# Selective state-space block followed by a routed top-2 mixture of experts

A Trainium2 kernel in raw Bass, and a series of changes to it. Each change is traced through the code, then its result is given.

The kernel runs eight blocks of 512 positions through a state-space scan with sixteen states, and sends each position to two of eight experts. For each block and state, ACT exponentiates, DVE scans and multiplies, and PE accumulates; the scan's input is scaled by ACT and transposed by PE into PSUM banks for the steps in `BY_PE`, and written by Pool for those in `BY_POOL`. In block 0 `step0(k)` on ACT, DVE and PE also carries the convolution for blocks 1 and 2, the routing and the first softplus steps, while Pool sorts positions into slots and prepares block 1. Apart from PE's pull-ahead of weight loads, every engine is an in-order queue, and counted semaphores such as `h_rdy`, `p_rdy`, `dbu_rdy`, `u_rdy` and `x_half` are what order one engine after another. Banks and small buffers such as `dbu`, `dbuT` and `h_sb` are reused in turn.

## The kernel

This version passes the check below. Parts that the changes do not touch are left out, as marked.

~~~python
import numpy as np
import concourse.bass as bass
from concourse import mybir
from contextlib import ExitStack
FP32 = mybir.dt.float32
FP16 = mybir.dt.float16
ALU = mybir.AluOpType
ACT = mybir.ActivationFunctionType
AX = mybir.AxisListType
def build(nc, x, norm_w, w_in, conv_w, conv_b, x_proj, dt_proj, dt_b, a_log, d_par, w_out,
          w_router, w_gu, w_dn, ident, rank8, before, tri, lanes, lanes16, xn_rows, y_slots, b_rows, out):
    P = 128
    NB, T, H = 8, 512, 128
    HW = H + 2
    TT = T // P
    NT = NB * TT
    NH = 2
    C = NH * P
    S = 16
    K = conv_w.shape[0]
    R = dt_proj.shape[0]
    E, F = w_gu.shape[0], w_gu.shape[2] // 2
    NF = 3
    FS = F // NF
    FW = F - (NF - 1) * FS
    FN = [FS] * (NF - 1) + [FW]
    NJ = 72
    assert NJ * P >= 2 * NT * P + E * (P - 1)
    CH = 4
    NXS = 5
    NW = 4
    ND = 3
    TURNED, SKIPPED0 = 11, (7, 8)
    LN_EPS = 1e-5
    RMS_EPS = float(np.finfo(np.float32).eps)
    ST_ROOT, ST_NORM = 6, 13
    XH_HEAD = 24
    NG8, NSLOT = 8, 2
    MAGIC = 12582912.0
    ctx = ExitStack()
    with ctx:
        def sb(name, shape, dt=FP32):
            return ctx.enter_context(nc.sbuf_tensor(name, shape, dt))
        def sem(name):
            return ctx.enter_context(nc.semaphore(name))
# ... lines 46 to 153 left out
        bank = [ctx.enter_context(nc.psum_tensor(f"bank{i}", [P, 512], FP32)) for i in range(8)]
        DBU = bank[0:2]
        XD = bank[5]
        HT = [bank[2 + q][:, :].rearrange("p (a c) -> p a c", a=2) for q in range(2)]
        YB = bank[2:4]
        FB = bank[4:6]
        GB, UB = bank[6], bank[7]
        DAB2, DAB3 = (bank[0], bank[1]), (bank[0], bank[1], bank[5])
        XHB, LGB, MAP = bank[6], bank[7], bank[6]
# ... lines 163 to 170 left out
                   dut_mm dut_rdy yb_mm g_rdy o_mm o_rdy o_out""".split()
        s = {k: sem(k) for k in names}
        def wait(eng, name, val):
            if val > 0:
                eng.wait_ge(s[name], val)
        SLOTS = [(1, k) for k in range(4, S)] + [(b, k) for b in (2, 3, 4) for k in range(S)] + [(5, k) for k in range(12)]
        assert len(SLOTS) == NJ
        TILE = {b * S + k: j for j, (b, k) in enumerate(SLOTS)}
        def tile(g):
            return TILE.get(g)
        HOT_STEP = {12: (0, 1), 13: (2, 3), 14: (4, 5), 15: (6, 7)}
        MAP_STEP = {13: (0, 1), 14: (2, 3), 15: (4, 5)}
        LOGITS_AT = {0: (3,), 3: (4,), 4: (5,), 6: (6, 7)}
        LATE_ROWS = {1: (24, 28), 4: (28, 32)}
        def b_turn(k):
            return {0: 4, 1: 5, 3: 6, 5: 7}.get(k)
        BY_PE = [k for k in range(1, S)] + [6 * S + k for k in (3, 5, 6, 7, 8, 9, 10, 11, 12, 13, 14, 15)] + [7 * S + k for k in range(2, S)]
        BY_POOL = [n for n in range(S, NB * S) if n not in BY_PE]
        IN_SBUF = [0] + BY_PE[:-(S - 2)] + [7 * S + 1] + BY_PE[-(S - 2):]
        def turned_before(n):
            return sum(m < n for m in BY_PE)
        def pooled_before(n):
            return sum(m < n for m in BY_POOL)
        def da_of(n):
            return da[IN_SBUF.index(n) % ND]
        SUMMED = [5, 0, 1, 2, 6, 7]
        ADDED = [(b, c) for b in SUMMED for c in range(2)] + [(3, 0), (4, 0), (3, 1), (4, 1)]
        EACH = {5: [0] * 14 + [1, 2],
                6: [1, 2, 2, 1, 2, 2, 2, 2, 2, 2, 2, 2, 2, 2, 2, 1],
                7: [2, 2, 3, 2, 2, 3, 2, 2, 3, 2, 3, 2, 2, 2, 0, 0]}
        SUM_AT = {6 * S + 7: [(5, 0)], 6 * S + 9: [(5, 1)], 6 * S + 12: [(0, 0)], 6 * S + 13: [(0, 1)], 6 * S + 14: [(1, 0), (1, 1)],
                  7 * S + 6: [(2, 0)], 7 * S + 7: [(2, 1)], 7 * S + 8: [(6, 0)], 7 * S + 9: [(6, 1)]}
        COMBINE_AT = {6 * S + 14: 0, 6 * S + 15: 1, 7 * S + 8: 2}
# ... lines 204 to 209 left out
        SKIPPED = {6: (1, 2), 7: (2, 4)}
        ROWS_AT = {b: 1 if b == 6 else 0 for b in range(NB - 1)}
        STEPS_AT = {b: (4, 6) if b == 6 else (2, 3) for b in range(NB - 1)}
        LOG_AT = {b: 10 if b == 6 else 9 for b in range(NB - 1)}
        SKIP_AT, CONV0, TANH0, UNIT0 = 9, (6, 7), 8, 9
        PROJECT_AT = {b: 11 if b > 5 else 10 for b in range(1, NB)}
        COLS_AT = {5: 14, 6: 14}
        RAISE_AT, CORRECT_AT = ([{b: at[b == 6] for b in range(1, NB - 1)} for at in (((4, 5), (5, 7)), ((7, 8), (9, 10)))])
        DELTA_AT, SCALE_AT = ([{b: at[b == 6] for b in range(1, NB - 1)} for at in (((10, 11), (11, 12)), ((12, 13), (12, 13)))])
        def z_step(b):
            return {13: 1, 15: 0} if b == 0 else {7: 1, 11: 0} if b == 6 else {4: 1, 6: 0}
# ... lines 221 to 236 left out
        FIRST, REST = 16 * 3, 16 * 11
        XP = ((0, 4), (4, 12), (12, 22), (22, 32))
        @block.sync
        def _(sp):
# ... lines 241 to 248 left out
            def rows_kept(i):
                sp.wait_ge(s["xn_w"], (i + 1) * NT // 2)
                sp.wait_ge(s["wt_set"], 2)
                n = NT // 2
# ... lines 253 to 257 left out
            def weights(j):
                wait(sp, "dn_mm", j - NW + 1)
                i = j % NW
                e = sp.value_load(texp[0:1, bass.ds(j, 1)], min_val=0, max_val=E - 1)
                sp.dma_start(wgu_sb[i][:, :], w_gu[bass.ds(e, 1), :, :].rearrange("a p f -> p (a f)")).then_inc(s[f"w_in{i}"], 16)
                sp.dma_start(wd_sb[i][:, :, :].rearrange("p c h -> p (c h)"),
                             w_dn[bass.ds(e, 1), :, :].rearrange("a p f -> p (a f)")).then_inc(s[f"w_in{i}"], 16)
# ... lines 265 to 268 left out
            def rows_in(b, c):
# ... lines 270 to 272 left out
                wait(sp, "dbu_p", pooled_before(S + CH * (m - 1)))
                sp.dma_start(b_ring[c % 2], b_rows[bass.ds(b * 2 * S + c * CH, CH), :].rearrange("(a s) t -> a (s t)", a=1).to_broadcast([P, CH * T])).then_inc(s[f"b_in{c % 2}"], 16)
            def spread_rows(dst, row, n):
                src_of = b_rows[bass.ds(row, n), :].rearrange("(a s) t -> a (s t)", a=1).to_broadcast([P, n * T])
# ... lines 277 to 321 left out
            out_rows_in(1, 0)
            sp.wait_ge(s["texp_rdy"], 1)
            for j in range(NW):
                weights(j)
# ... lines 326 to 344 left out
        def correct(eng, ops, b, hf):
            eng.wait_ge(s["sp_corr"], b)
            eng.wait_ge(s["sp_sum"], 2 * b + hf + 1)
            ops.tensor_tensor(sp_m[:, hf, :], sp_m[:, hf, :], sp_e[:, hf, :], ALU.subtract).then_inc(s["sp_rem"], 1)
        def remainder(eng, ops, b, halves=(0, 1)):
            for hf in halves:
                raise_sum(eng, ops, b, hf)
            for hf in halves:
                correct(eng, ops, b, hf)
        def softplus(eng, ops, b, q, halves=(0, 1)):
            eng.wait_ge(s["sp_ln"], b + 2)
            wait(eng, "da_rdy", 2 * S * (b - 1))
            if b == 1:
                eng.wait_ge(s["p_rdy"], 8)
            for hf in halves:
                eng.wait_ge(s["sp_rem"], 2 * b + hf + 1)
                ops.tensor_tensor(delta[q][:, hf, :], sp_d[:, hf, :], sp_m[:, hf, :], ALU.add).then_inc(s["delta_rdy"], 1)
# ... lines 362 to 368 left out
        def _(act):
# ... lines 370 to 379 left out
            def totals_out():
                act.wait_ge(s["tot_mm"], 1)
                nc.scalar.activation(totc[:, :], LGB[:, 0:2], ACT.Copy).then_inc(s["tot_out"], 1)
            def ranks_out():
                act.wait_ge(s["rk_mm"], 1)
                nc.scalar.activation(wgu_sb[2][:, 0:NT * E + E], LGB[:, 0:NT * E + E], ACT.Copy).then_inc(s["rk_out"], 1)
            def spread_choices():
                act.wait_ge(s["top_rdy"], 1)
                nc.scalar.activation(p2[:, :], kk[:, :], ACT.Exp).then_inc(s["exp_rt"], 1)
            root(ST_ROOT, slice(0, TT))
            xh_out(0)
            def decay(n):
                b, k = n // S, n % S
                i = IN_SBUF.index(n)
                for hf in range(NH):
                    if i >= ND:
                        act.wait_ge(s["h_rdy"], 2 * IN_SBUF[i - ND] + hf + 1)
                    if k == 0:
                        act.wait_ge(s["delta_rdy"], 2 * b + hf + 1)
# ... lines 399 to 410 left out
            def scaled(n):
                b, k = n // S, n % S
                q = b % 2
                if n == 1:
                    act.wait_ge(s["dut_rdy"], 2)
                elif n - 2 in BY_PE:
                    act.wait_ge(s["dbu_rdy"], 2 * turned_before(n - 1))
                else:
                    act.wait_ge(s["h_rdy"], 2 * (n - 1))
                    if b:
                        act.wait_ge(s["dut_rdy"], 2 * (b - 4))
                for t in range(TT):
                    last = nc.scalar.activation(dbuT[k % 2][:, t, :], duT[:, t, :], ACT.Copy,
                                                scale=bc_sb[q][:, t, k:k + 1])
                last.then_inc(s["dbuT_a"], 1)
            def input_turned(i):
                if i == 1:
                    act.wait_ge(s["o_rdy"], 5)
                for c in range(2):
                    act.wait_ge(s["dut_mm"], 2 * i + c + 1)
                    at = bank[2 + c] if i == 0 else FB[1 - c]
                    nc.scalar.activation(duT[:, 2 * c:2 * c + 2, :], at[:, :].rearrange("p (a c) -> p a c", a=2),
                                         ACT.Copy).then_inc(s["dut_rdy"], 1)
            def step0(k):
                if k + 2 < S:
                    scaled(k + 2)
                if k in z_step(0):
                    z_gate(0, k)
                if k + 2 < S:
                    decay(k + 2)
                elif k + 1 == S:
                    decay_bank(S, 0)
                if k == 3:
                    half_tanh(1, 1)
                if b_turn(k) is not None:
                    xh_out(b_turn(k))
                if k == 6:
                    rows(1)
                if k in (7, 8):
                    magnitudes(1, k - 7)
                    vanishing(1, k - 7)
                if k == 8:
                    rounded(1)
                    corrected(1)
                    totals_out()
                    logarithm(1)
                    ranks_out()
                if k == 9:
                    spread_choices()
                if k in (11, 14):
                    half_tanh(2, k // 14)
            def step(b, k):
                g = b * S + k
                prev, here, nxt, nn = tile(g - 1), tile(g), tile(g + 1), tile(g + 2)
                more = b < NB - 1
                if b < 6:
                    decay_bank(g, 1)
                elif b == 6:
                    if k == 0:
                        decay_bank(g, 1)
                        y_evac(b - 1)
                        input_turned(1)
                    if k + 1 < S and g + 1 not in BY_PE:
# ... lines 474 to 536 left out
            def z_gate(b, k):
                i, hf = z_turn(b, k), z_step(b)[k]
                if i == 0:
                    wait(act, "g_rdy", 2 * b)
                act.wait_ge(s["z_mm"], 2 * b + i + 1)
                if 0 < b < 6:
                    if i == 0:
                        act.wait_ge(s["z_rdy"], 2 * b)
                        wait(act, "o_rdy", b - 1)
                    if b == 1:
                        act.wait_ge(s["dbuT_a"], S - 1)
                    nc.scalar.activation(du_t[:, hf, :], z_bank(b)[:, :], ACT.Copy)
                nc.scalar.activation(zs_sb[:, hf, :], z_bank(b)[:, :], ACT.Tanh, scale=0.5).then_inc(s["z_th"], 1)
                if 0 < b < 6:
                    act.wait_ge(s["z_th"], 2 * b + i + 1)
                    nc.scalar.activation(zs_sb[:, hf, :], zs_sb[:, hf, :], ACT.Identity, bias=sign_sb[:, 0:1]).then_inc(s["z_one"], 1)
# ... lines 553 to 580 left out
            def silu(c, hf):
# ... lines 582 to 584 left out
                nc.scalar.activation(u_sb[c % 3][:, hf, :], FB[hf][:, :], ACT.Silu,
                                     bias=cb_sb[:, hf:hf + 1]).then_inc(s["u_rdy"], 1)
            def half_tanh(c, hf):
                act.wait_ge(s["xc_mm"], 2 * c + hf + 1)
                wait(act, "du_rdy", 2 * (c - 2))
                if c == 2:
                    act.wait_ge(s["p_rdy"], 16)
                at = u_sb[c % 3][:, hf, :]
                nc.scalar.activation(at, FB[0][:, :], ACT.Tanh, scale=0.5,
                                     bias=cbh_sb[:, hf:hf + 1]).then_inc(s["x_th"], 1)
                act.wait_ge(s["x_th"], 2 * (c - 1) + hf + 1)
                nc.scalar.activation(at, at, ACT.Identity, scale=0.5, bias=sign_sb[:, 2:3]).then_inc(s["x_half"], 1)
            def rows(c):
                act.wait_ge(s["br_mm"], c + 1)
                wait(act, "b_st", 16 * c)
                nc.scalar.activation(bct, FB[0][0:2 * S + R, :], ACT.Copy).then_inc(s["bct_rdy"], 1)
            def magnitudes(c, hf):
                if hf == 0:
                    wait(act, "delta_rdy", 2 * c)
                act.wait_ge(s["v_mm"], 2 * c + hf + 1)
                at = FB[0 if c else hf]
                if c:
                    nc.scalar.activation(sp_m[:, hf, :], at[:, :], ACT.Relu, bias=dtb_sb[:, hf:hf + 1])
                nc.scalar.activation(sp_y[:, hf, :], at[:, :], ACT.Abs, bias=dtb_sb[:, hf:hf + 1]).then_inc(s["v_out"], 1)
            def vanishing(c, hf):
                act.wait_ge(s["v_out"], 2 * c + hf + 1)
                nc.scalar.activation(sp_y[:, hf, :], sp_y[:, hf, :], ACT.Exp, scale=-1.0).then_inc(s["sp_exp"], 1)
            def rounded(c):
                act.wait_ge(s["sp_exp"], 2 * c + 2)
                nc.scalar.activation(sp_d[:, :, :], sp_y[:, :, :], ACT.Identity, bias=sign_sb[:, 0:1]).then_inc(s["sp_w"], 1)
            def corrected(c):
                act.wait_ge(s["sp_w"], c)
                nc.scalar.activation(sp_e[:, :, :], sp_d[:, :, :], ACT.Identity, bias=sign_sb[:, 1:2]).then_inc(s["sp_corr"], 1)
            def logarithm(c):
                act.wait_ge(s["sp_corr"], c)
                nc.scalar.activation(sp_d[:, :, :], sp_d[:, :, :], ACT.Ln).then_inc(s["sp_ln"], 1)
# ... lines 621 to 658 left out
        def _(pool):
            with nc.allow_non_contiguous_dma(reason="taps over all partitions"):
                pool.dma_start(cw_sb[:, :, :].rearrange("p k c -> p (k c)"),
                               conv_w.rearrange("(a k) c -> a (k c)", a=1).to_broadcast([P, K * C])).then_inc(s["in_taps"], 16)
            nc.gpsimd.memset(xhT[:, :, 0:K - 1], 0.0).then_inc(s["x_pad"], 1)
            nc.gpsimd.memset(bct_full[:, :], 0.0).then_inc(s["x_pad"], 1)
# ... lines 665 to 667 left out
            for i in range(2):
                nc.gpsimd.memset(ends[i][:, 0:E], 0.0).then_inc(s["ones"], 1)
            pool.wait_ge(s["in_first"], FIRST)
            pool.wait_ge(s["in_taps"], 16)
# ... lines 672 to 676 left out
            def normal(n0, n1):
                for n in range(n0, n1):
                    nc.gpsimd.tensor_scalar(xn_all[:, n, 0:H], x_sb[:, n, :], mean[:, n:n + 1], rstd[:, n:n + 1],
                                            ALU.subtract, ALU.mult).then_inc(s["xn_w"], 1)
            pool.wait_ge(s["st"], ST_NORM)
            normal(0, TT)
            pool.wait_ge(s["st"], 2 * ST_NORM)
            normal(TT, NT)
            pool.wait_ge(s["in_rest"], REST)
            nc.gpsimd.tensor_scalar(wo_sb[:, :, :], wo_sb[:, :, :], 0.5, 1.0, ALU.mult, ALU.mult).then_inc(s["w_scaled"], 1)
            for hf in range(NH):
                nc.gpsimd.tensor_scalar(dd_sb[:, hf, :], id_sb[:, :], d_sb[:, hf:hf + 1], 1.0, ALU.mult, ALU.mult).then_inc(s["dd_rdy"], 1)
            for b in range(NB):
                pool.wait_ge(s["xh_w"], b * TT + TT)
                pool.wait_ge(s["xn_w"], b * TT + TT)
                nc.gpsimd.tensor_tensor(acc[:, b * TT:(b + 1) * TT, :], x_sb[:, b * TT:(b + 1) * TT, :],
                                        xn_all[:, b * TT:(b + 1) * TT, 0:H], ALU.add).then_inc(s["acc_w"], 1)
            cnt = [0]
            def rt(ins):
                cnt[0] += 1
                ins.then_inc(s["rt"], 1)
                pool.wait_ge(s["rt"], cnt[0])
            def tree(dst, v, t4, t2, op):
                rt(nc.gpsimd.tensor_tensor(t4, v[:, :, 0:4], v[:, :, 4:8], op))
                rt(nc.gpsimd.tensor_tensor(t2, t4[:, :, 0:2], t4[:, :, 2:4], op))
                rt(nc.gpsimd.tensor_tensor(dst, t2[:, :, 0], t2[:, :, 1], op))
            pool.wait_ge(s["oh_out"], 1)
# ... lines 704 to 719 left out
            rt(nc.gpsimd.tensor_scalar(base[:, :], base[:, :], float(P), 0.0, ALU.mult, ALU.add))
            rt(nc.gpsimd.tensor_tensor(rank, rank, base[:, :].unsqueeze(1).to_broadcast([P, NT, E]), ALU.add))
            for c, oh in enumerate((oh1, oh2)):
                rt(nc.gpsimd.tensor_tensor(key, oh, rank, ALU.mult))
                tree(slotf[:, c * NT:(c + 1) * NT], key, red4, red2, ALU.add)
            nc.gpsimd.tensor_copy(slot[:, :, :].rearrange("p c n -> p (c n)"), slotf[:, :]).then_inc(s["slot_rdy"], 1)
            rt(nc.gpsimd.tensor_scalar(hi[:, :], slotf[:, :], -63.5, 1.0 / P, ALU.add, ALU.mult))
            rt(nc.gpsimd.tensor_scalar(hi[:, :], hi[:, :], MAGIC, 0.0, ALU.add, ALU.add))
            rt(nc.gpsimd.tensor_scalar(hi[:, :], hi[:, :], -MAGIC, 0.0, ALU.add, ALU.add))
            rt(nc.gpsimd.tensor_scalar(lo[:, :], hi[:, :], -float(P), 0.0, ALU.mult, ALU.add))
            nc.gpsimd.tensor_tensor(lo16[:, :], lo[:, :], slotf[:, :], ALU.add).then_inc(s["lohi_rdy"], 1)
            nc.gpsimd.tensor_copy(hi16[:, :], hi[:, :]).then_inc(s["lohi_rdy"], 1)
            for hf in range(NH):
                correct(pool, nc.gpsimd, 1, hf)
            softplus(pool, nc.gpsimd, 1, 1)
            input_scale(pool, nc.gpsimd, 1, 1)
            for e in range(E):
                rt(nc.gpsimd.tensor_scalar(tkey[:, :, e], lanes_sb[0:1, 0:NJ], ends[1][0:1, E + e:E + e + 1], 1.0,
                                           ALU.is_ge, ALU.mult))
            tree(tsum[:, :], tkey, tred4, tred2, ALU.add)
            nc.gpsimd.tensor_scalar(texp[:, 0:NJ], tsum[:, :], float(E - 1), None, ALU.min).then_inc(s["texp_rdy"], 1)
            def load(j):
                i = j % NXS
                wait(pool, "wt_rdy", j - NXS + 1)
                nc.gpsimd.indirect_dma_start(xs[i][:, :], None, xn_rows,
                                             bass.IndirectOffsetOnAxis(ap=src[:, j:j + 1], axis=0)).then_inc(s[f"xs_in{i}"], 16)
            def scaled(n):
                b, k = n // S, n % S
                if k == 0:
                    pool.wait_ge(s["du_rdy"], 2 * b + 2)
                c = k // CH
                if k % CH == 0 or n - 1 not in BY_POOL:
                    pool.wait_ge(s[f"b_in{c % 2}"], 16 * ((b - 1) * 2 + c // 2 + 1))
                pool.wait_ge(s["h_rdy"], 2 * (n - 1))
                nc.gpsimd.tensor_tensor(dbu[k % 2][:, :, :], du[b % 2][:, :, :],
                                        b_ring[c % 2][:, k % CH, :].unsqueeze(1).to_broadcast([P, NH, T]),
                                        ALU.mult).then_inc(s["dbu_p"], 1)
            def step(b, k):
                g = b * S + k
                if g + 1 in BY_POOL:
                    scaled(g + 1)
                j = tile(g)
                if j is not None and j + NXS - 1 < NJ:
                    load(j + NXS - 1)
                if b < NB - 1:
                    front(b + 1, (b + 1) % 2, k)
                if 0 < b < 6:
                    if k in (6, 9):
                        gate_z(b, k == 9)
                    if k == S - 2:
                        residual(b - 1)
# ... lines 771 to 787 left out
            def gathered(b, c, t):
                n = b * TT + t
                off = bass.IndirectOffsetOnAxis(ap=slot[:, c, n:n + 1], axis=0)
                name = f"{('first', 'both')[c]}{b}"
                if b in SUMMED:
                    i = SUMMED.index(b)
                    if t == 0:
                        wait(pool, "part_mm", i - 3)
                    nc.gpsimd.indirect_dma_start(yg[i % 4][:, c, t * H:(t + 1) * H], None, y_slots, off).then_inc(s[name], 16)
                else:
                    if t == 0 and c:
                        pool.wait_ge(s[f"first{b}"], 16 * TT)
                    elif t == 0:
                        pool.wait_ge(s["o_rdy"], b + 1)
                    nc.gpsimd.indirect_dma_start(acc[:, n, :], None, y_slots, off, compute_op=ALU.add).then_inc(s[name], 16)
            def gathers(b, k):
                for i, ((b0, c), t) in enumerate(ADD_AT[b * S + k]):
                    if i == 0:
                        pool.wait_ge(s["h_rdy"], 2 * (S * b + k) + 1)
                    else:
                        pool.wait_ge(s["p_rdy"], 2 * (S * b + k) + i)
                    gathered(b0, c, t)
            pool.wait_ge(s["dbu_rdy"], 2 * (S - 2))
            scaled(S)
            def first_loads(k):
                if k == 1:
                    pool.wait_ge(s["xn_o0"], 16)
                    pool.wait_ge(s["xn_o1"], 16)
                    pool.wait_ge(s["src_rdy"], 1)
                    load(0)
                load(k)
            for b in range(1, NB):
                for k in range(S):
                    step(b, k)
                    if b == 1 and 1 <= k < NXS - 1:
# ... lines 823 to 830 left out
        def _(dve):
# ... lines 832 to 863 left out
            def rows_normed(n0, n1):
                for n in range(n0, n1):
                    nc.vector.tensor_scalar(xh_all[:, n, :], x_sb[:, n, :], mean[:, n:n + 1], sxh[:, n:n + 1],
                                            ALU.subtract, ALU.mult).then_inc(s["xh_w"], 1)
            def choices():
                bcast = lambda v: v[:, :].unsqueeze(2).to_broadcast([P, NT, E])
                ranks = rank_sb[:, :].unsqueeze(1).to_broadcast([P, NT, E])
                dve.wait_ge(s["in_rest"], REST)
                dve.wait_ge(s["lgmm"], NT)
                st(nc.vector.tensor_copy(lg, LGB[:, 0:NT * E].rearrange("p (n e) -> p n e", e=E)))
                for m, oh in ((m1, oh1), (m2, oh2)):
                    st(nc.vector.tensor_reduce(m[:, :], lg, AX.X, ALU.max))
                    st(nc.vector.tensor_tensor(key, lg, bcast(m), ALU.is_equal))
                    st(nc.vector.tensor_tensor(key, key, ranks, ALU.mult))
                    st(nc.vector.tensor_reduce(kk[:, :], key, AX.X, ALU.max))
                    last = nc.vector.tensor_tensor(oh, bcast(kk), ranks, ALU.is_equal)
                    if m is m1:
                        st(last)
                        st(nc.vector.scalar_tensor_tensor(lg, oh, -3.0e38, lg, ALU.mult, ALU.add))
                last.then_inc(s["oh_out"], 1)
            def weights():
                dve.wait_ge(s["exp_rt"], 1)
                st(nc.vector.tensor_scalar(p1[:, :], p2[:, :], 1.0, None, ALU.add))
                st(nc.vector.reciprocal(p1[:, :], p1[:, :]))
                st(nc.vector.tensor_tensor(p2[:, :], p2[:, :], p1[:, :], ALU.mult))
                st(nc.vector.tensor_tensor(p2[:, :], p2[:, :], p1[:, :], ALU.subtract))
                for i, p in enumerate((p1, p2)):
                    nc.vector.tensor_scalar(xn_all[:, :, H + i], p[:, :], 0.5, None, ALU.mult).then_inc(s["wt_set"], 1)
            def one_hots(g):
                n0, v0, i = g * NG8, g % (NT // NG8) * NG8, g % NSLOT
                spread = lambda v, n: v.unsqueeze(1).to_broadcast([P, n, NG8])
                if g == 0:
                    dve.wait_ge(s["lohi_rdy"], 2)
                if g >= NSLOT:
                    dve.wait_ge(s["map_mm"], NG8 * (g - NSLOT + 1))
                nc.vector.tensor_tensor(lo_oh[i][:, :, :], lane128, spread(lo16[:, n0:n0 + NG8], P), ALU.is_equal).then_inc(s["lo_rdy"], 1)
                nc.vector.tensor_tensor(hi_val[i][:, :, :], lane72, spread(hi16[:, n0:n0 + NG8], NJ), ALU.is_equal).then_inc(s["hi_set"], 1)
                dve.wait_ge(s["hi_set"], g + 1)
                nc.vector.tensor_tensor(hi_val[i][:, :, :], hi_val[i][:, :, :], spread(val[:, v0:v0 + NG8], NJ), ALU.mult).then_inc(s["hi_rdy"], 1)
            def sources():
                dve.wait_ge(s["map_mm"], 2 * NT)
                st(nc.vector.tensor_copy(second, MAP[:, NJ:2 * NJ]))
                st(nc.vector.tensor_tensor(which[:, :], MAP[:, 0:NJ], second, ALU.add))
                st(nc.vector.tensor_scalar(wts, which[:, :], 0.0, None, ALU.is_gt))
                nc.vector.scalar_tensor_tensor(src[:, 0:NJ], which[:, :], 2048.0, wts, ALU.add, ALU.subtract).then_inc(s["src_rdy"], 1)
                dve.wait_ge(s["src_rdy"], 1)
                nc.vector.tensor_scalar(second, second, 0.0, None, ALU.not_equal).then_inc(s["which_rdy"], 1)
            stats(0)
            norms(0, TT, 1)
# ... lines 913 to 917 left out
            def scan(b, k, hf):
                n = b * S + k
                at = bank_of(b, 2 * k + hf)[:, :]
                dve.wait_ge(s["da_rdy"], 2 * n + hf + 1)
                if n in BY_PE:
                    dve.wait_ge(s["dbu_rdy"], 2 * turned_before(n) + hf + 1)
                    inp = at
                elif n == 0:
                    dve.wait_ge(s["dbu_0"], NH)
                    inp = dbu[0][:, hf, :]
                else:
                    wait(dve, "dbu_p", pooled_before(n) + 1)
                    inp = dbu[k % 2][:, hf, :]
                if b == NB - 1 and k == 1 and hf == 0:
                    dve.wait_ge(s["dut_rdy"], 6)
                elif b == NB - 1 and k == 1:
                    wait(dve, "p_rdy", 2 * S * b + 1)
                nc.vector.tensor_tensor_scan(at, da_of(n)[:, hf, :] if n in IN_SBUF else at, inp, 0.0,
                                             ALU.mult, ALU.add).then_inc(s["h_rdy"], 1)
            def product(b, k, hf):
                c = k // CH
# ... lines 939 to 946 left out
                if hf == 0:
                    wait(dve, "acc_mm", 2 * (S * b + k - 1))
                dve.wait_ge(s["h_rdy"], 2 * (b * S + k) + hf + 1)
                nc.vector.tensor_tensor(h_sb[k % 2][:, hf, :], bank_of(b, 2 * k + hf)[:, :], row, ALU.mult).then_inc(s["p_rdy"], 1)
            def gate(b):
# ... lines 952 to 954 left out
                for hf in range(NH):
                    nc.vector.tensor_tensor(g_sb[:, hf, :], zs_sb[:, hf, :], YB[hf][:, :], ALU.mult).then_inc(s["g_rdy"], 1)
            def unit(c, hf):
                dve.wait_ge(s["x_half"], 2 * (c - 1) + hf + 1)
                at = u_sb[c % 3][:, hf, :]
                nc.vector.scalar_tensor_tensor(at, FB[0][:, :], cb_sb[:, hf:hf + 1], at,
                                               ALU.add, ALU.mult).then_inc(s["u_rdy"], 1)
            def store(b, at):
                wait(dve, "o_mm", b + 1)
# ... lines 964 to 981 left out
            def step0(k):
# ... lines 983 to 985 left out
                product(0, k, 1)
                if k == 0:
                    unit(1, 0)
                if k in LATE_ROWS:
                    rows_normed(*LATE_ROWS[k])
                if k == 5:
                    st(nc.vector.reciprocal(irms[:, :], sxh))
                    st(nc.vector.tensor_tensor(irms[:, :], irms[:, :], rstd, ALU.mult))
                if k == 4:
                    unit(1, 1)
                if k == 7:
                    choices()
                if k in (11, 14):
                    unit(2, k // 14)
                if k in z_step(0):
                    z_gate(0, k)
                if k == 10:
                    weights()
                for g in HOT_STEP.get(k, ()):
                    one_hots(g)
            def step(b, k):
                j = tile(b * S + k)
                scan(b, k, 0)
                if b >= 6:
                    scan(b, k, 1)
                if j is not None:
                    first_product(j)
                product(b, k, 0)
                if b < 6:
                    scan(b, k, 1)
                if j is not None:
                    second_product(j)
                product(b, k, 1)
# ... lines 1019 to 1032 left out
            def z_gate(b, k):
                i, hf = z_turn(b, k), z_step(b)[k]
                wait(dve, "z_rdy", 2 * b + i)
                dve.wait_ge(s["z_th"], 2 * b + i + 1)
                nc.vector.scalar_tensor_tensor(zs_sb[:, hf, :], zs_sb[:, hf, :], 1.0, z_bank(b)[:, :], ALU.add,
                                               ALU.mult).then_inc(s["z_rdy"], 1)
# ... lines 1039 to 1041 left out
            def one_more(hf):
                dve.wait_ge(s["sp_exp"], hf + 1)
                nc.vector.tensor_scalar(sp_d[:, hf, :], sp_y[:, hf, :], 1.0, None, ALU.add).then_inc(s["sp_one"], 1)
            def lost(hf):
                dve.wait_ge(s["sp_one"], hf + 1)
                nc.vector.scalar_tensor_tensor(sp_y[:, hf, :], sp_d[:, hf, :], -1.0, sp_y[:, hf, :],
                                               ALU.add, ALU.subtract).then_inc(s["sp_sum"], 1)
            def regained(hf):
                dve.wait_ge(s["sp_sum"], hf + 1)
                dve.wait_ge(s["sp_relu"], hf + 1)
                nc.vector.tensor_tensor(sp_m[:, hf, :], sp_m[:, hf, :], sp_y[:, hf, :], ALU.subtract).then_inc(s["sp_rem"], 1)
            def first_step(hf):
                dve.wait_ge(s["sp_ln"], hf + 1)
# ... lines 1055 to 1091 left out
        def _(pe):
            MM = nc.tensor.matmul
# ... lines 1094 to 1096 left out
            def xh_turn(b):
                if b > 0:
                    pe.wait_ge(s["xhT_c"], b)
                for t in range(TT):
                    pe.wait_ge(s["xh_w"], b * TT + t + 1)
                    last = nc.tensor.transpose(XHB[:, t * P:(t + 1) * P], xh_all[:, b * TT + t, :], id_sb[:, :])
                last.then_inc(s["xh_pe"], 1)
# ... lines 1104 to 1108 left out
            def totals():
                pe.wait_ge(s["sel_rdy"], 1)
                pe.wait_ge(s["ones"], 1)
                for i in range(2):
                    last = MM(LGB[:, i:i + 1], sel_v[:, i * P:(i + 1) * P], one_sb[:, :], start=True, stop=True)
                last.then_inc(s["tot_mm"], 1)
            def ranking():
                pe.wait_ge(s["tot_out"], 1)
                col = lambda i: totc[:, i:i + 1].to_broadcast([P, P])
                MM(LGB[:, 0:NT * E], before_sb[:, :], sel_v, start=True, stop=False)
                for i in range(2):
                    MM(LGB[:, 0:NT * E], col(i), tri_sb[:, i, 0:NT * E], start=False, stop=(i == 1))
                for i in range(2):
                    last = MM(LGB[:, NT * E:NT * E + E], col(i), tri_sb[:, i, NT * E:], start=(i == 0), stop=(i == 1))
                last.then_inc(s["rk_mm"], 1)
            def inverse(g):
                pe.wait_ge(s["lo_rdy"], g + 1)
                pe.wait_ge(s["hi_rdy"], g + 1)
                at = g // (NT // NG8) * NJ
                for i in range(NG8):
                    MM(MAP[:, at:at + NJ], lo_oh[g % NSLOT][:, :, i], hi_val[g % NSLOT][:, :, i], start=(g == 0 and i == 0),
                       stop=(g == 7 and i == NG8 - 1)).then_inc(s["map_mm"], 1)
            sel_v = sel[:, :, :].rearrange("p n e -> p (n e)")
            def dbu_turn(b, k, halves=(0, 1)):
                n = b * S + k
                pe.wait_ge(s["dbuT_a"], turned_before(n) + 1)
                for hf in halves:
                    wait(pe, "p_rdy", freed(b, 2 * k + hf))
                    at = bank_of(b, 2 * k + hf)
                    for t in range(TT):
                        last = nc.tensor.transpose(at[:, t * P:(t + 1) * P], dbuT[k % 2][:, t, hf * P:(hf + 1) * P], id_sb[:, :])
                    last.then_inc(s["dbu_rdy"], 1)
            def input_turn(b, q):
                pe.wait_ge(s["du_rdy"], 2 * b + 2)
                if b:
                    pe.wait_ge(s["bc_rdy"], 1 + max(b - 5, 0))
                if b == 6:
                    pe.wait_ge(s["u_rdy"], 2 * NB)
                if b == 7:
                    pe.wait_ge(s["z_rdy"], 2 * b)
                    pe.wait_ge(s["o_rdy"], b - 1)
                    wait(pe, "p_rdy", 2 * b * S - 2)
                for i in range(2):
# ... lines 1152 to 1156 left out
                    last.then_inc(s["dut_mm"], 1)
            def accumulate(n):
                b, k = n // S, n % S
                if b == NB - 1 and k > TURNED:
# ... lines 1161 to 1175 left out
            def skip(b, banks=(0, 1)):
                if b == 0:
                    pe.wait_ge(s["dd_rdy"], NH)
                for i in banks:
                    for t in (2 * i, 2 * i + 1):
                        for hf in range(NH):
                            last = MM(HT[i][:, t % 2, hf * P:(hf + 1) * P], u_sb[b % 3][:, hf, t * P:(t + 1) * P], dd_sb[:, hf, :],
                                      start=False, stop=False, skip_group_check=True)
            def conv(c, hf, taps):
                at = FB[hf if c == 0 else 0]
                if 0 in taps:
                    if c in (1, 2) and hf:
                        pe.wait_ge(s["u_rdy"], 2 * c + 1)
                    elif c == 1:
                        pe.wait_ge(s["sp_relu"], 1)
# ... lines 1191 to 1205 left out
            def rows(c):
                pe.wait_ge(s["u_rdy"], 2 * c + 2)
                if c == 0:
                    pe.wait_ge(s["in_rest"], REST)
                elif c == 7:
                    pe.wait_ge(s["dut_rdy"], 4)
                elif c > 1:
                    pe.wait_ge(s["z_rdy"], 2 * (c - 1))
                for hf in range(NH):
                    last = MM(FB[0][0:2 * S + R, :], xp_sb[:, hf, :], u_sb[c % 3][:, hf, :], start=(hf == 0), stop=(hf == 1))
                last.then_inc(s["br_mm"], 1)
# ... lines 1217 to 1234 left out
            def z_mm(b, k):
                i, hf = z_turn(b, k + 1), z_step(b)[k + 1]
                if i and 0 < b < 6:
                    pe.wait_ge(s["z_th"], 2 * b + 1)
                elif i:
                    pe.wait_ge(s["z_rdy"], 2 * b + 1)
                else:
                    if b == 0:
                        pe.wait_ge(s["rk_out"], 1)
                    elif b < NB - 1:
                        pe.wait_ge(s["v_out"], 2 * b + 4)
                    else:
                        pe.wait_ge(s["dut_rdy"], 6)
                MM(z_bank(b)[:, :], wz_sb[:, hf * P:(hf + 1) * P], xhT[:, b, K - 1:], start=True,
                   stop=True).then_inc(s["z_mm"], 1)
# ... lines 1250 to 1273 left out
            def last_parts(c):
# ... lines 1275 to 1279 left out
                for h in range(2):
                    MM((GB, UB)[h][:, 0:2 * H], id_sb[:, :], yg[i % 4][:, c, 2 * h * H:2 * (h + 1) * H], start=(c == 0), stop=False,
                       skip_group_check=True)
            def project(b, at, half=None):
                pe.wait_ge(s["g_rdy"], 2 * b + 2)
                for t in range(TT) if half is None else (2 * half, 2 * half + 1):
# ... lines 1286 to 1297 left out
            def down(j):
                wait(pe, "hid_rdy", j + 1)
                wait(pe, "ys_rdy", j)
                wait(pe, "xt_rdy", min(j + 3, NJ))
                for c in range(NF):
                    last = MM(XD[:, P:P + H], hid[j % 2][0:FN[c], c * P:(c + 1) * P], wd_sb[j % NW][0:FN[c], c, :], start=(c == 0), stop=(c == NF - 1))
                last.then_inc(s["dn_mm"], 1)
            def gate(j):
                pe.wait_ge(s["xt_rdy"], j + 1)
                pe.wait_ge(s[f"w_in{j % NW}"], 32 * (j // NW + 1))
                wait(pe, "ga_rdy", j)
                for c in range(NF):
                    last = MM(GB[0:FW, c * P:(c + 1) * P], wgu_sb[j % NW][:, c * FS:c * FS + FW], xT[j % 2][:, :], start=True, stop=True)
                last.then_inc(s["g_mm"], 1)
            def up(j):
                wait(pe, "hid_rdy", j)
                for c in range(NF):
                    last = MM(UB[0:FW, c * P:(c + 1) * P], wgu_sb[j % NW][:, F + c * FS:F + c * FS + FW], xT[j % 2][:, :], start=True, stop=True)
                last.then_inc(s["u_mm"], 1)
            def step0(k):
                if k > 1:
                    dbu_turn(0, k, (1,))
                if k > 0:
                    accumulate(k - 1)
                if k + 1 < S:
                    dbu_turn(0, k + 1, (0, 1) if k == 0 else (0,))
                for g in MAP_STEP.get(k, ()):
                    inverse(g)
                if k in (1, 2):
                    conv(1, 1, (2 * k - 2, 2 * k - 1))
                if k == 5:
                    rows(1)
                if k in SKIPPED0:
                    skip(0, (SKIPPED0.index(k),))
                if k == 8:
                    totals()
                    ranking()
                if k in (9, 10):
                    conv(2, 0, (2 * k - 18, 2 * k - 17))
                if k in (12, 13):
                    conv(2, 1, (2 * k - 24, 2 * k - 23))
                if k + 1 in z_step(0):
                    z_mm(0, k)
                if b_turn(k) is not None:
                    xh_turn(b_turn(k))
                for i in LOGITS_AT.get(k, ()):
                    logits(i)
                if k == 7:
                    steps_mm(1, 0)
                    steps_mm(1, 1)
                if k in (0, 4):
                    keep(LGB[:, 2 * C - 2 * H + 2 * E:])
                if k >= 12:
                    keep(MAP[:, 2 * NJ:], k == 12)
                    keep(MAP[:, 2 * NJ:], False)
            def step(b, k):
# ... lines 1354 to 1409 left out
                elif k == PROJECT_AT[b]:
                    pe.wait_ge(s["w_scaled"], 7)
                    pe.wait_ge(s["u_rdy"], 2 * (b + 2) + 1)
                    project(b - 1, FB[0])
                for b0, c in SUM_AT.get(g, ()):
# ... lines 1415 to 1456 left out
_IN = ["x", "norm_w", "w_in", "conv_w", "conv_b", "x_proj", "dt_proj", "dt_b", "a_log", "d_par", "w_out",
       "w_router", "w_gu", "w_dn", "ident", "rank8", "before", "tri", "lanes", "lanes16"]
def kernel(L0_attn_x, L0_attn_norm_w, L0_attn_in_proj_w, L0_attn_conv_w, L0_attn_conv_b, L0_attn_x_proj_w,
# ... lines 1460 to 1474 left out
    arrays = {
# ... lines 1476 to 1490 left out
        "rank8": np.tile(8.0 - np.arange(8, dtype=np.float32), (128, 1)),
        "before": np.triu(np.ones((128, 128), np.float32), 1),
        "tri": np.concatenate([np.kron(np.triu(np.ones((32, 32)), 1), np.eye(8)), np.tile(np.eye(8), (32, 1))],
                              axis=1).astype(np.float32).reshape(2, 128, 264).transpose(1, 0, 2),
        "lanes": np.arange(72, dtype=np.float32).reshape(1, 72),
        "lanes16": np.concatenate([np.tile(np.repeat(np.arange(128), 8), (128, 1)), np.tile(np.repeat(np.arange(72), 8), (128, 1)),
# ... lines 1497 to 1500 left out
    for name in _IN:
        a = np.ascontiguousarray(arrays[name])
        sent[f"in_{name}"] = a
        args.append(nc.dram_tensor(f"in_{name}", a.shape, mybir.dt.from_np(a.dtype), kind="ExternalInput").ap())
    out = nc.dram_tensor("out", (4096, 128), FP32, kind="ExternalOutput").ap()
    xn_rows = nc.dram_tensor("xn_rows", (8 * 512, 130), FP32, kind="Internal").ap()
    y_slots = nc.dram_tensor("y_slots", (72 * 128, 128), FP32, kind="Internal").ap()
    b_rows = nc.dram_tensor("b_rows", (8 * 32, 512), FP32, kind="Internal").ap()
# ... lines 1509 to 1512 left out
~~~

## The check

Each version is built for the chip and then run in the instruction-level simulator with its race detector on. The run must end, and the outputs must be finite and agree with the reference within bounds. A version can fail by a data race (a PSUM bank conflict among them), a semaphore race, a deadlock, NaN or inf, wrong values, a read of memory that it has not written, or a refusal by the build. The simulator fills memory that was never written with NaN and refuses most reads of bytes that still belong to an earlier tile.

## Change 1, to the kernel above

~~~diff
--- before.py
+++ after.py
@@ -180,7 +180,7 @@
             return TILE.get(g)
         HOT_STEP = {12: (0, 1), 13: (2, 3), 14: (4, 5), 15: (6, 7)}
         MAP_STEP = {13: (0, 1), 14: (2, 3), 15: (4, 5)}
-        LOGITS_AT = {0: (3,), 3: (4,), 4: (5,), 6: (6, 7)}
+        LOGITS_AT = {1: (3,), 3: (4,), 4: (5,), 6: (6, 7)}
         LATE_ROWS = {1: (24, 28), 4: (28, 32)}
         def b_turn(k):
             return {0: 4, 1: 5, 3: 6, 5: 7}.get(k)
@@ -450,15 +450,16 @@
                     magnitudes(1, k - 7)
                     vanishing(1, k - 7)
                 if k == 8:
-                    rounded(1)
-                    corrected(1)
                     totals_out()
-                    logarithm(1)
-                    ranks_out()
                 if k == 9:
                     spread_choices()
-                if k in (11, 14):
-                    half_tanh(2, k // 14)
+                    rounded(1)
+                    ranks_out()
+                if k == 10:
+                    corrected(1)
+                    logarithm(1)
+                if k in (12, 15):
+                    half_tanh(2, k // 15)
             def step(b, k):
                 g = b * S + k
                 prev, here, nxt, nn = tile(g - 1), tile(g), tile(g + 1), tile(g + 2)
@@ -750,7 +751,10 @@
                 c = k // CH
                 if k % CH == 0 or n - 1 not in BY_POOL:
                     pool.wait_ge(s[f"b_in{c % 2}"], 16 * ((b - 1) * 2 + c // 2 + 1))
-                pool.wait_ge(s["h_rdy"], 2 * (n - 1))
+                if n == S:
+                    pool.wait_ge(s["dbu_rdy"], 2 * (S - 2))
+                else:
+                    pool.wait_ge(s["h_rdy"], 2 * (n - 1))
                 nc.gpsimd.tensor_tensor(dbu[k % 2][:, :, :], du[b % 2][:, :, :],
                                         b_ring[c % 2][:, k % CH, :].unsqueeze(1).to_broadcast([P, NH, T]),
                                         ALU.mult).then_inc(s["dbu_p"], 1)
@@ -807,7 +811,6 @@
                     else:
                         pool.wait_ge(s["p_rdy"], 2 * (S * b + k) + i)
                     gathered(b0, c, t)
-            pool.wait_ge(s["dbu_rdy"], 2 * (S - 2))
             scaled(S)
             def first_loads(k):
                 if k == 1:
@@ -1315,27 +1318,33 @@
                     last = MM(UB[0:FW, c * P:(c + 1) * P], wgu_sb[j % NW][:, F + c * FS:F + c * FS + FW], xT[j % 2][:, :], start=True, stop=True)
                 last.then_inc(s["u_mm"], 1)
             def step0(k):
-                if k > 1:
-                    dbu_turn(0, k, (1,))
-                if k > 0:
-                    accumulate(k - 1)
-                if k + 1 < S:
-                    dbu_turn(0, k + 1, (0, 1) if k == 0 else (0,))
+                if k == 1:
+                    dbu_turn(0, 2, (0,))
+                    accumulate(0)
+                    dbu_turn(0, 2, (1,))
+                else:
+                    if k > 2:
+                        dbu_turn(0, k, (1,))
+                    if k > 0:
+                        accumulate(k - 1)
+                    if k + 1 < S:
+                        dbu_turn(0, k + 1, (0, 1) if k == 0 else (0,))
                 for g in MAP_STEP.get(k, ()):
                     inverse(g)
-                if k in (1, 2):
-                    conv(1, 1, (2 * k - 2, 2 * k - 1))
+                if k in (2, 3):
+                    conv(1, 1, (2 * k - 4, 2 * k - 3))
                 if k == 5:
                     rows(1)
                 if k in SKIPPED0:
                     skip(0, (SKIPPED0.index(k),))
                 if k == 8:
                     totals()
+                if k == 9:
                     ranking()
-                if k in (9, 10):
-                    conv(2, 0, (2 * k - 18, 2 * k - 17))
-                if k in (12, 13):
-                    conv(2, 1, (2 * k - 24, 2 * k - 23))
+                if k in (10, 11):
+                    conv(2, 0, (2 * k - 20, 2 * k - 19))
+                if k in (13, 14):
+                    conv(2, 1, (2 * k - 26, 2 * k - 25))
                 if k + 1 in z_step(0):
                     z_mm(0, k)
                 if b_turn(k) is not None:
~~~

This change moves `logits(3)`, `ranking`, the `conv` calls, `ranks_out`, the softplus steps and `half_tanh(2, hf)` to later places in `step0`, reorders `dbu_turn(0, 2)`, and makes `scaled(S)` wait on `dbu_rdy` instead of `h_rdy`. Two things are to be checked: whether `unit(2, hf)` at steps 11 and 14 gets its `x_half` without a circular wait, and whether `dbu_rdy` alone protects `dbu[0]`.

DVE keeps `unit(2, k // 14)` in steps 11 and 14, while ACT runs `half_tanh(2, k // 15)` in steps 12 and 15. For `unit(2, 0)`, ACT's step 12 needs `dbu_rdy` 24 in `scaled(14)` and `h_rdy` 24 in `decay(14)`. Both come without DVE passing step 11, so `x_half` reaches 3.

`unit(2, 1)` needs 4. That count stands in ACT's step 15 behind `decay_bank(S, 0)`. Step 16 is not in `IN_SBUF`, so `scan(1, 0, 0)` takes its decay from its own bank, which that call fills. The bank index `2 * k + hf` is 0 there and 30 for `product(0, 15, 0)`; as multiples of 2 and 3, both fall on `bank[0]` in `DAB2` and `DAB3`. ACT must await that product, the 31st `p_rdy`. DVE has given 30, and the product is in step 15 behind `unit(2, 1)`. The circle is closed.

`dbu[0]` is safe: `dbu_rdy` 28 needs `dbuT_a` 14, and `scaled(2)` on ACT waited for `h_rdy` 2, both reads by `scan(0, 0, hf)`.

Verdict: it deadlocks.

Result: the version deadlocked.

~~~text
DeadlockException: Deadlock detected!
simulate(): machine quiescent with 14 timeline(s) still parked — deadlock:
  Core 0: ACT waits for DVE, DVE waits for ACT.
  Core 0: ACT is stuck at I-2053 (EventSemaphore, just before kernel.py:409): p_rdy (Sem202) is 30 and must be >= 31. DVE I-5261 (TensorTensor, kernel.py:953) would add 1, but comes 12 instructions after I-5242, where DVE is stuck; 225 more instructions would add to it.
  Core 0: DVE is stuck at I-5242 (TensorScalarPtr, kernel.py:963): x_half (Sem208) is 3 and must be >= 4. ACT I-2059 (Activation, kernel.py:597) would add 1, but 
~~~

## Change 2, to the kernel above

~~~diff
--- before.py
+++ after.py
@@ -180,7 +180,7 @@
             return TILE.get(g)
         HOT_STEP = {12: (0, 1), 13: (2, 3), 14: (4, 5), 15: (6, 7)}
         MAP_STEP = {13: (0, 1), 14: (2, 3), 15: (4, 5)}
-        LOGITS_AT = {0: (3,), 3: (4,), 4: (5,), 6: (6, 7)}
+        LOGITS_AT = {1: (3,), 3: (4,), 4: (5,), 6: (6, 7)}
         LATE_ROWS = {1: (24, 28), 4: (28, 32)}
         def b_turn(k):
             return {0: 4, 1: 5, 3: 6, 5: 7}.get(k)
@@ -436,6 +436,10 @@
                     scaled(k + 2)
                 if k in z_step(0):
                     z_gate(0, k)
+                if k == 9:
+                    ranks_out()
+                if k == 15:
+                    half_tanh(2, 1)
                 if k + 2 < S:
                     decay(k + 2)
                 elif k + 1 == S:
@@ -450,15 +454,15 @@
                     magnitudes(1, k - 7)
                     vanishing(1, k - 7)
                 if k == 8:
-                    rounded(1)
-                    corrected(1)
                     totals_out()
-                    logarithm(1)
-                    ranks_out()
                 if k == 9:
                     spread_choices()
-                if k in (11, 14):
-                    half_tanh(2, k // 14)
+                    rounded(1)
+                if k == 10:
+                    corrected(1)
+                    logarithm(1)
+                if k == 12:
+                    half_tanh(2, 0)
             def step(b, k):
                 g = b * S + k
                 prev, here, nxt, nn = tile(g - 1), tile(g), tile(g + 1), tile(g + 2)
@@ -807,7 +811,6 @@
                     else:
                         pool.wait_ge(s["p_rdy"], 2 * (S * b + k) + i)
                     gathered(b0, c, t)
-            pool.wait_ge(s["dbu_rdy"], 2 * (S - 2))
             scaled(S)
             def first_loads(k):
                 if k == 1:
@@ -995,14 +998,16 @@
                     unit(1, 1)
                 if k == 7:
                     choices()
-                if k in (11, 14):
-                    unit(2, k // 14)
+                if k == 15:
+                    unit(2, 1)
                 if k in z_step(0):
                     z_gate(0, k)
                 if k == 10:
                     weights()
                 for g in HOT_STEP.get(k, ()):
                     one_hots(g)
+                if k == 12:
+                    unit(2, 0)
             def step(b, k):
                 j = tile(b * S + k)
                 scan(b, k, 0)
~~~

This change delays `logits(3)`, the softplus steps, `ranks_out`, `half_tanh(2, hf)` and `unit(2, hf)` within `step0`, and deletes the `dbu_rdy` wait before `scaled(S)`. Two things are to be checked: whether `unit(2, 0)`, placed behind `one_hots`, raises `u_rdy` for `conv(2, 1)` without a circular wait, and whether the `h_rdy` wait in `scaled(S)` covers every earlier access to the bytes of `dbu[0]`.

PE's `conv(2, 1)` starts in step 12 and waits for `u_rdy` >= 5. `silu(0, hf)` and `unit(1, hf)` give four; `unit(2, 0)`, last in DVE's step 12, gives the fifth. In front of it `one_hots(0)` and `one_hots(1)` need `lohi_rdy` >= 2 and, being below `NSLOT`, no `map_mm`. The ranks behind `lohi_rdy` pass through `ranking` in PE's step 8 and `ranks_out` in ACT's step 9.

`unit(2, 0)` also needs `x_half` >= 3 from `half_tanh(2, 0)` in ACT's step 12. Ahead of that, `scaled(14)` needs `dbu_rdy` 24, given at the head of PE's step 12 in front of `conv(2, 1)`, and `decay(14)` needs `h_rdy` 24 from step 11. `conv(2, 0)` ran in steps 9 and 10. The chain ends without `conv(2, 1)`.

`scaled(S)` writes `dbu[0]` after `h_rdy` >= 30. The reads by `scan(0, 0, hf)` are counts 1 and 2. Count 30 is `scan(0, 14, 1)`, which itself waits for `dbu_rdy` >= 2 * 13 + 2 = 28, the deleted count. Both orders remain.

Verdict: it passes the check.

Result: the version passed the check.

## Change 3, on top of change 2

~~~diff
--- before.py
+++ after.py
@@ -690,9 +690,9 @@
             nc.gpsimd.tensor_scalar(wo_sb[:, :, :], wo_sb[:, :, :], 0.5, 1.0, ALU.mult, ALU.mult).then_inc(s["w_scaled"], 1)
             for hf in range(NH):
                 nc.gpsimd.tensor_scalar(dd_sb[:, hf, :], id_sb[:, :], d_sb[:, hf:hf + 1], 1.0, ALU.mult, ALU.mult).then_inc(s["dd_rdy"], 1)
+            pool.wait_ge(s["xh_w"], NT)
+            pool.wait_ge(s["xn_w"], NT)
             for b in range(NB):
-                pool.wait_ge(s["xh_w"], b * TT + TT)
-                pool.wait_ge(s["xn_w"], b * TT + TT)
                 nc.gpsimd.tensor_tensor(acc[:, b * TT:(b + 1) * TT, :], x_sb[:, b * TT:(b + 1) * TT, :],
                                         xn_all[:, b * TT:(b + 1) * TT, 0:H], ALU.add).then_inc(s["acc_w"], 1)
             cnt = [0]
@@ -733,15 +733,18 @@
             rt(nc.gpsimd.tensor_scalar(lo[:, :], hi[:, :], -float(P), 0.0, ALU.mult, ALU.add))
             nc.gpsimd.tensor_tensor(lo16[:, :], lo[:, :], slotf[:, :], ALU.add).then_inc(s["lohi_rdy"], 1)
             nc.gpsimd.tensor_copy(hi16[:, :], hi[:, :]).then_inc(s["lohi_rdy"], 1)
+            rt(nc.gpsimd.tensor_tensor(tkey[:, :, :], lanes_sb[0:1, 0:NJ].unsqueeze(2).to_broadcast([1, NJ, E]),
+                                       ends[1][0:1, E:2 * E].unsqueeze(1).to_broadcast([1, NJ, E]), ALU.subtract))
+            rt(nc.gpsimd.tensor_scalar(tkey[:, :, :], tkey[:, :, :], 0.0, 1.0, ALU.is_ge, ALU.mult))
+            tree(tsum[:, :], tkey, tred4, tred2, ALU.add)
+            nc.gpsimd.tensor_scalar(texp[:, 0:NJ], tsum[:, :], float(E - 1), None, ALU.min).then_inc(s["texp_rdy"], 1)
+            pool.wait_ge(s["u_rdy"], 5)
             for hf in range(NH):
                 correct(pool, nc.gpsimd, 1, hf)
-            softplus(pool, nc.gpsimd, 1, 1)
+            softplus(pool, nc.gpsimd, 1, 1, (0,))
+            pool.wait_ge(s["hi_rdy"], 4)
+            softplus(pool, nc.gpsimd, 1, 1, (1,))
             input_scale(pool, nc.gpsimd, 1, 1)
-            for e in range(E):
-                rt(nc.gpsimd.tensor_scalar(tkey[:, :, e], lanes_sb[0:1, 0:NJ], ends[1][0:1, E + e:E + e + 1], 1.0,
-                                           ALU.is_ge, ALU.mult))
-            tree(tsum[:, :], tkey, tred4, tred2, ALU.add)
-            nc.gpsimd.tensor_scalar(texp[:, 0:NJ], tsum[:, :], float(E - 1), None, ALU.min).then_inc(s["texp_rdy"], 1)
             def load(j):
                 i = j % NXS
                 wait(pool, "wt_rdy", j - NXS + 1)
@@ -754,7 +757,11 @@
                 c = k // CH
                 if k % CH == 0 or n - 1 not in BY_POOL:
                     pool.wait_ge(s[f"b_in{c % 2}"], 16 * ((b - 1) * 2 + c // 2 + 1))
-                pool.wait_ge(s["h_rdy"], 2 * (n - 1))
+                if n == S:
+                    pool.wait_ge(s["dbu_rdy"], 2 * (S - 2))
+                    pool.wait_ge(s["hi_rdy"], 6)
+                else:
+                    pool.wait_ge(s["h_rdy"], 2 * (n - 1))
                 nc.gpsimd.tensor_tensor(dbu[k % 2][:, :, :], du[b % 2][:, :, :],
                                         b_ring[c % 2][:, k % CH, :].unsqueeze(1).to_broadcast([P, NH, T]),
                                         ALU.mult).then_inc(s["dbu_p"], 1)
~~~

This change gathers the `xh_w` and `xn_w` waits, computes `texp` earlier with fewer instructions, and puts new `u_rdy`, `hi_rdy` and `dbu_rdy` waits around the Pool queue's softplus and `scaled(S)`. Two things are to be checked: whether the `wgu_sb` and `wd_sb` bytes are free when the earlier `texp_rdy` releases `weights`, and whether the `u_rdy` and `hi_rdy` counts are reached without needing `delta_rdy` first.

`ranks_out` lands the ranks in `wgu_sb[2]`. Pool turns them into `slotf` through `rt(...)` calls, each waiting for its own count, all ahead of `slot_rdy`. The new `tkey` instructions stand behind that. What the move takes from in front of `texp_rdy` is `correct`, `softplus` and `input_scale`, which prepare block 1 from `sp_m`, `sp_e` and `sp_d`. So `weights(0)` to `weights(3)`, held by `texp_rdy`, overwrite ranks already consumed.

`u_rdy` 5 is `unit(2, 0)` in DVE's step 12, and `hi_rdy` 4 and 6 are `one_hots(3)` and `one_hots(5)` in steps 13 and 14. `one_hots(0)` needs `lohi_rdy` 2, raised in front of the `u_rdy` wait. The later ones need `map_mm` 16 and 32 from `inverse(1)` and `inverse(3)` in PE's steps 13 and 14, past `conv(2, 1)`, which waits for the `u_rdy` 5 already given. `decay(n)` asks for `delta_rdy` at `k == 0` alone, and ACT's steps 10 to 13 call n = 12 to 15. None of these waits needs block 1's delta. `dbu_rdy` 28 follows `scaled(2)` on ACT, which awaited both reads of `dbu[0]`.

Verdict: it passes the check.

Result: the version passed the check.

## Change 4, on top of change 3

~~~diff
--- before.py
+++ after.py
@@ -1327,27 +1327,33 @@
                     last = MM(UB[0:FW, c * P:(c + 1) * P], wgu_sb[j % NW][:, F + c * FS:F + c * FS + FW], xT[j % 2][:, :], start=True, stop=True)
                 last.then_inc(s["u_mm"], 1)
             def step0(k):
-                if k > 1:
-                    dbu_turn(0, k, (1,))
-                if k > 0:
-                    accumulate(k - 1)
-                if k + 1 < S:
-                    dbu_turn(0, k + 1, (0, 1) if k == 0 else (0,))
+                if k == 1:
+                    dbu_turn(0, 2, (0,))
+                    accumulate(0)
+                    dbu_turn(0, 2, (1,))
+                else:
+                    if k > 2:
+                        dbu_turn(0, k, (1,))
+                    if k == 9:
+                        ranking()
+                    if k > 0:
+                        accumulate(k - 1)
+                    if k + 1 < S:
+                        dbu_turn(0, k + 1, (0, 1) if k == 0 else (0,))
                 for g in MAP_STEP.get(k, ()):
                     inverse(g)
-                if k in (1, 2):
-                    conv(1, 1, (2 * k - 2, 2 * k - 1))
+                if k in (2, 3):
+                    conv(1, 1, (2 * k - 4, 2 * k - 3))
                 if k == 5:
                     rows(1)
                 if k in SKIPPED0:
                     skip(0, (SKIPPED0.index(k),))
                 if k == 8:
                     totals()
-                    ranking()
-                if k in (9, 10):
-                    conv(2, 0, (2 * k - 18, 2 * k - 17))
-                if k in (12, 13):
-                    conv(2, 1, (2 * k - 24, 2 * k - 23))
+                if k in (10, 11):
+                    conv(2, 0, (2 * k - 20, 2 * k - 19))
+                if k in (13, 14):
+                    conv(2, 1, (2 * k - 26, 2 * k - 25))
                 if k + 1 in z_step(0):
                     z_mm(0, k)
                 if b_turn(k) is not None:
~~~

This change reorders `dbu_turn(0, 2)` around `accumulate(0)`, moves `ranking` to step 9 ahead of `accumulate(8)`, and shifts the `conv(1, 1)` and `conv(2, hf)` calls one step later. Two things are to be checked: whether `ranking` gets `tot_out` without needing tensor work queued behind it, and whether the later `conv(2, hf)` calls let Pool's `u_rdy` and `hi_rdy` waits end without a cycle.

`totals` stays in PE's step 8, and `totals_out` answers it in ACT's step 8. Ahead of `totals_out` stand `scaled(10)`, needing `dbu_rdy` 16 from the head of PE's step 8, `decay(10)`, needing `h_rdy` 16, and `magnitudes(1, 1)`, fed by `steps_mm(1, 1)` in PE's step 7. All of that is issued before `ranking`, so `tot_out` arrives. The reply, `ranks_out` in ACT's step 9, stands behind `scaled(11)`, needing `dbu_rdy` 18; `dbu_turn(0, 9, (1,))` gives it directly in front of `ranking`.

`conv(2, 0)` now ends in PE's step 11, in time for `half_tanh(2, 0)` in ACT's step 12 and `unit(2, 0)` in DVE's step 12, which raises `u_rdy` to 5. Pool raised `lohi_rdy` before waiting there, so `one_hots(0)` in front of `unit(2, 0)` runs. `hi_rdy` 4 is `one_hots(3)`, needing `map_mm` 16 from `inverse(1)` in PE's step 13, ahead of `conv(2, 1)`. `hi_rdy` 6 needs `map_mm` 32 from `inverse(3)` in step 14, behind a `conv(2, 1)` whose wait for `u_rdy` 5 is already met. No link leads back to Pool's later work.

Verdict: it passes the check.

Result: the version passed the check.

## Change 5, on top of change 2

This one passes the check and is taken as given; later changes start from it.

~~~diff
--- before.py
+++ after.py
@@ -754,7 +754,11 @@
                 c = k // CH
                 if k % CH == 0 or n - 1 not in BY_POOL:
                     pool.wait_ge(s[f"b_in{c % 2}"], 16 * ((b - 1) * 2 + c // 2 + 1))
-                pool.wait_ge(s["h_rdy"], 2 * (n - 1))
+                if n == S:
+                    pool.wait_ge(s["dbu_rdy"], 2 * (S - 2))
+                    pool.wait_ge(s["hi_rdy"], 6)
+                else:
+                    pool.wait_ge(s["h_rdy"], 2 * (n - 1))
                 nc.gpsimd.tensor_tensor(dbu[k % 2][:, :, :], du[b % 2][:, :, :],
                                         b_ring[c % 2][:, k % CH, :].unsqueeze(1).to_broadcast([P, NH, T]),
                                         ALU.mult).then_inc(s["dbu_p"], 1)
@@ -1320,27 +1324,33 @@
                     last = MM(UB[0:FW, c * P:(c + 1) * P], wgu_sb[j % NW][:, F + c * FS:F + c * FS + FW], xT[j % 2][:, :], start=True, stop=True)
                 last.then_inc(s["u_mm"], 1)
             def step0(k):
-                if k > 1:
-                    dbu_turn(0, k, (1,))
-                if k > 0:
-                    accumulate(k - 1)
-                if k + 1 < S:
-                    dbu_turn(0, k + 1, (0, 1) if k == 0 else (0,))
+                if k == 1:
+                    dbu_turn(0, 2, (0,))
+                    accumulate(0)
+                    dbu_turn(0, 2, (1,))
+                else:
+                    if k > 2:
+                        dbu_turn(0, k, (1,))
+                    if k == 9:
+                        ranking()
+                    if k > 0:
+                        accumulate(k - 1)
+                    if k + 1 < S:
+                        dbu_turn(0, k + 1, (0, 1) if k == 0 else (0,))
                 for g in MAP_STEP.get(k, ()):
                     inverse(g)
-                if k in (1, 2):
-                    conv(1, 1, (2 * k - 2, 2 * k - 1))
+                if k in (2, 3):
+                    conv(1, 1, (2 * k - 4, 2 * k - 3))
                 if k == 5:
                     rows(1)
                 if k in SKIPPED0:
                     skip(0, (SKIPPED0.index(k),))
                 if k == 8:
                     totals()
-                    ranking()
-                if k in (9, 10):
-                    conv(2, 0, (2 * k - 18, 2 * k - 17))
-                if k in (12, 13):
-                    conv(2, 1, (2 * k - 24, 2 * k - 23))
+                if k in (10, 11):
+                    conv(2, 0, (2 * k - 20, 2 * k - 19))
+                if k in (13, 14):
+                    conv(2, 1, (2 * k - 26, 2 * k - 25))
                 if k + 1 in z_step(0):
                     z_mm(0, k)
                 if b_turn(k) is not None:
~~~

## Change 6, on top of change 5

~~~diff
--- before.py
+++ after.py
@@ -690,9 +690,9 @@
             nc.gpsimd.tensor_scalar(wo_sb[:, :, :], wo_sb[:, :, :], 0.5, 1.0, ALU.mult, ALU.mult).then_inc(s["w_scaled"], 1)
             for hf in range(NH):
                 nc.gpsimd.tensor_scalar(dd_sb[:, hf, :], id_sb[:, :], d_sb[:, hf:hf + 1], 1.0, ALU.mult, ALU.mult).then_inc(s["dd_rdy"], 1)
+            pool.wait_ge(s["xh_w"], NT)
+            pool.wait_ge(s["xn_w"], NT)
             for b in range(NB):
-                pool.wait_ge(s["xh_w"], b * TT + TT)
-                pool.wait_ge(s["xn_w"], b * TT + TT)
                 nc.gpsimd.tensor_tensor(acc[:, b * TT:(b + 1) * TT, :], x_sb[:, b * TT:(b + 1) * TT, :],
                                         xn_all[:, b * TT:(b + 1) * TT, 0:H], ALU.add).then_inc(s["acc_w"], 1)
             cnt = [0]
@@ -754,11 +754,7 @@
                 c = k // CH
                 if k % CH == 0 or n - 1 not in BY_POOL:
                     pool.wait_ge(s[f"b_in{c % 2}"], 16 * ((b - 1) * 2 + c // 2 + 1))
-                if n == S:
-                    pool.wait_ge(s["dbu_rdy"], 2 * (S - 2))
-                    pool.wait_ge(s["hi_rdy"], 6)
-                else:
-                    pool.wait_ge(s["h_rdy"], 2 * (n - 1))
+                pool.wait_ge(s["h_rdy"], 2 * (n - 1))
                 nc.gpsimd.tensor_tensor(dbu[k % 2][:, :, :], du[b % 2][:, :, :],
                                         b_ring[c % 2][:, k % CH, :].unsqueeze(1).to_broadcast([P, NH, T]),
                                         ALU.mult).then_inc(s["dbu_p"], 1)
~~~

This change makes the Pool queue wait for all `NT` counts of `xh_w` and `xn_w` before its first `acc` addition, and returns `scaled(S)` to its `h_rdy` wait. Two things are to be checked: whether `xh_w` reaches `NT` without needing any Pool instruction behind that wait, and whether `h_rdy` at `2 * (n - 1)` covers every earlier access to the bytes of `dbu[0]`.

`NT` is 32, and in the version it starts from the trip b = 7 waits for `b * TT + TT`, which is 7 * 4 + 4 = 32. All Pool work behind the loop already followed that count; only the additions for b = 0 to 6 move behind it. `xn_w` is raised 32 times by Pool's own `normal(0, TT)` and `normal(TT, NT)`, in front of the wait. `xh_w` comes from DVE's `rows_normed`, one count per row. `LATE_ROWS` puts rows 24 to 27 in step 1 and 28 to 31 in step 4, ahead of `unit(1, 1)`. DVE reaches step 4 on `da_rdy` and `dbu_rdy` from ACT and PE, and the `dd_rdy` that `skip` needs is raised in front of Pool's wait. So 32 is reached.

`scaled(S)` has n = 16 and waits for `h_rdy` >= 30 before it writes `dbu[0]`. The reads by `scan(0, 0, hf)` are counts 1 and 2. Count 30 belongs to `scan(0, 14, 1)`, which waits for `dbu_rdy` >= 28. The write follows both reads, and DVE gives count 30 without `dbu_p`, which `scan` asks for only from n = 16.

Verdict: it passes the check.

Result: the version passed the check.

## Change 7, on top of change 5

~~~diff
--- before.py
+++ after.py
@@ -436,10 +436,6 @@
                     scaled(k + 2)
                 if k in z_step(0):
                     z_gate(0, k)
-                if k == 9:
-                    ranks_out()
-                if k == 15:
-                    half_tanh(2, 1)
                 if k + 2 < S:
                     decay(k + 2)
                 elif k + 1 == S:
@@ -458,11 +454,12 @@
                 if k == 9:
                     spread_choices()
                     rounded(1)
+                    ranks_out()
                 if k == 10:
                     corrected(1)
                     logarithm(1)
-                if k == 12:
-                    half_tanh(2, 0)
+                if k in (12, 15):
+                    half_tanh(2, k // 15)
             def step(b, k):
                 g = b * S + k
                 prev, here, nxt, nn = tile(g - 1), tile(g), tile(g + 1), tile(g + 2)
@@ -756,7 +753,6 @@
                     pool.wait_ge(s[f"b_in{c % 2}"], 16 * ((b - 1) * 2 + c // 2 + 1))
                 if n == S:
                     pool.wait_ge(s["dbu_rdy"], 2 * (S - 2))
-                    pool.wait_ge(s["hi_rdy"], 6)
                 else:
                     pool.wait_ge(s["h_rdy"], 2 * (n - 1))
                 nc.gpsimd.tensor_tensor(dbu[k % 2][:, :, :], du[b % 2][:, :, :],
@@ -1002,16 +998,14 @@
                     unit(1, 1)
                 if k == 7:
                     choices()
-                if k == 15:
-                    unit(2, 1)
+                if k in (12, 15):
+                    unit(2, k // 15)
                 if k in z_step(0):
                     z_gate(0, k)
                 if k == 10:
                     weights()
                 for g in HOT_STEP.get(k, ()):
                     one_hots(g)
-                if k == 12:
-                    unit(2, 0)
             def step(b, k):
                 j = tile(b * S + k)
                 scan(b, k, 0)
@@ -1331,8 +1325,6 @@
                 else:
                     if k > 2:
                         dbu_turn(0, k, (1,))
-                    if k == 9:
-                        ranking()
                     if k > 0:
                         accumulate(k - 1)
                     if k + 1 < S:
@@ -1347,6 +1339,8 @@
                     skip(0, (SKIPPED0.index(k),))
                 if k == 8:
                     totals()
+                if k == 9:
+                    ranking()
                 if k in (10, 11):
                     conv(2, 0, (2 * k - 20, 2 * k - 19))
                 if k in (13, 14):
~~~

This change moves `ranking`, `ranks_out` and `half_tanh(2, 1)` later within their steps and `unit(2, 0)` earlier within its step, and drops the `hi_rdy` wait from `scaled(S)`. Two things are to be checked: whether `half_tanh(2, 1)`, now behind `decay_bank(S, 0)`, and `unit(2, 1)` complete without a circular wait, and whether `dbu_rdy` alone orders the write of `dbu[0]` after earlier accesses to its bytes.

`half_tanh(2, 1)` ends ACT's step 15, behind `z_gate(0, 15)` and `decay_bank(S, 0)`. The first needs `z_mm(0, 14)`, which waits for `z_rdy` 1 from DVE's step 13. The second fills a bank that block 0 has used, and block 0's products end at `p_rdy` 32 with `product(0, 15, 1)`. DVE calls that product in step 15 in front of `unit(2, 1)`, so every product count of block 0 is raised before DVE asks for `x_half` 4. The decay of step 16 also needs block 1's delta, which Pool's `softplus` gives after `sp_ln` 3, `p_rdy` 8 and its `sp_rem` count, with no wait for `x_half`. `conv(2, 1)` in PE's steps 13 and 14 needs `u_rdy` 5 from `unit(2, 0)` in DVE's step 12. That follows `half_tanh(2, 0)` in ACT's step 12 and `conv(2, 0)` in PE's steps 10 and 11. None of these waits looks to a later step.

`scan(0, 0, hf)` reads `dbu[0]` at `h_rdy` counts 1 and 2. `scaled(2)` on ACT waits for `h_rdy` >= 2. `dbu_rdy` 28 is `dbu_turn(0, 14, (1,))`, which waits for `dbuT_a` >= 14, the count raised by `scaled(1)` to `scaled(14)`. Pool's write of `dbu[0]` is therefore ordered after both reads without `hi_rdy`.

Verdict: it passes the check.

Result: the version passed the check.
